# A change to a kernel

A Trainium2 kernel in raw Bass. Each change is traced through the code before it is run; then its result is given, and at the end why.

## The inputs

From the reference program:

~~~python
kernel_name = 'mk_xattn_ffn_d1_seqx_r4_dd53a2'
~~~

The reference program's inputs, by name, type and shape:

~~~text
x: float32 [16, 100, 256]
ctx_1024: float32 [16, 361, 256]
L0_xattn_q_w: float32 [256, 256]
L0_xattn_q_b: float32 [256]
L0_xattn_k_w: float32 [256, 256]
L0_xattn_k_b: float32 [256]
L0_xattn_v_w: float32 [256, 256]
L0_xattn_v_b: float32 [256]
L0_xattn_o_w: float32 [256, 256]
L0_xattn_o_b: float32 [256]
L0_ffn_router_w: float32 [8, 256]
L0_ffn_gate_w: float32 [8, 1024, 256]
L0_ffn_up_w: float32 [8, 1024, 256]
L0_ffn_down_w: float32 [8, 256, 1024]
~~~

## The kernel

This version passes the check below. Parts that the changes do not touch are left out, as marked.

~~~python
from contextlib import ExitStack
import numpy as np
import concourse.bass as bass
from concourse import mybir
F32 = mybir.dt.float32
F32R = mybir.dt.float32r
BF16 = mybir.dt.bfloat16
I32 = mybir.dt.int32
U32 = mybir.dt.uint32
ALU = mybir.AluOpType
ACT = mybir.ActivationFunctionType
AX = mybir.AxisListType
B, S, D = 16, 100, 256
H, DH, WINDOW = 16, 16, 64
E, FF, TOPK = 8, 1024, 2
EPS = 1e-5
TOK = B * S
P = 128
DC = D // P
HC = H // DC
FC = FF // P
NPAIR = B // 2
PT = 2 * S
QH = 4
NQ = 2 * H // QH
GRP = 4
ROWS = 112
TILE = GRP * ROWS
MAXT = -(-TOK // TILE)
REGION = (MAXT + 1) * TILE
RW = D + 1
MAXTILES = TOPK * TOK // TILE + E
NEG = -1e30
WT = DC * FF
WC = WT // 2
WCH = 6
WE = 3 * WT
FIELD = 6
assert MAXTILES < 1 << FIELD
C_ID, C_TRI, C_ONE, C_MASK = 0, 128, 256, 384
C_ROPE = C_MASK + S
C_PAR = C_ROPE + 4 * S
C_EXP = C_PAR + 2
C_BASE = C_EXP + E
C_THR = C_BASE + E
C_LT = C_THR + E * (MAXT - 1)
C_ALL = C_LT + (E + 1) * E
def shape_constants():
# ... lines 49 to 67 left out
    c[:, C_THR:C_LT] = np.tile(TILE * np.arange(1, MAXT), E)
# ... lines 69 to 73 left out
def build(nc, x, ctxT, wT, bT, brow, rwT, ffw, consts, rownum, padrows, out):
    ctx = ExitStack()
    with ctx:
        def sb(name, shape, dt=F32):
            return ctx.enter_context(nc.sbuf_tensor(name, shape, dt))
        def bank(name):
            return ctx.enter_context(nc.psum_tensor(name, [P, 512], F32))
        def sem(name):
            return ctx.enter_context(nc.semaphore(name))
        att_ctx = ctx.enter_context(ExitStack())
        def att_sb(name, shape, dt=F32):
            return att_ctx.enter_context(nc.sbuf_tensor(name, shape, dt))
        slots = nc.dram_tensor("slots", (E * REGION, RW), F32, kind="Internal").ap()
# ... lines 87 to 91 left out
        ones_bf = sb("ones_bf", [P, P], BF16)
        mask_bf = sb("mask_bf", [P, QH, S], BF16)
        attb = sb("attb", [P, 2, DC])
        biasrow = sb("biasrow", [S, 2, D])
# ... lines 96 to 101 left out
        rstd = sb("rstd", [S, 2])
        negmax = sb("negmax", [S, 4, QH])
        psums = sb("psums", [S, 2, H])
        rden = sb("rden", [S, 2, H])
# ... lines 106 to 122 left out
        before = sb("before", [S, 3, E], BF16)
# ... lines 124 to 151 left out
        qrot = att_sb("qrot", [P, 2, DC * 2, S])
        kblk = att_sb("kblk", [P, 2, DC, QH, PT])
        v_sb = att_sb("v_sb", [S, 2, 2, D])
        probs = att_sb("probs", [S, 3, QH, S])
        rdenx = att_sb("rdenx", [S, H, DH])
        probsT = att_sb("probsT", [S, 3, QH, S])
        rdenT = att_sb("rdenT", [P, DC, S])
        ev0 = att_sb("ev0", [P, DC, S])
# ... lines 160 to 177 left out
        b_o = bank("b_o")
        b_s = [bank(f"b_s{n}") for n in range(3)]
        b_pt = bank("b_pt")
        b_pv = bank("b_pv")
        b_gate = [b_s[0], b_s[1]]
        b_up = [b_s[2], b_pt]
        b_xt = [b_proj, b_pv]
        b_y = [b_o, b_small]
        wq, wk, wv, wo = (attw[:, n] for n in range(4))
        def tiles_of(engine, e):
            mask = (1 << FIELD) - 1
            word = engine.value_load(plan[0:1, bass.ds(e, 1)], min_val=0, max_val=(1 << 2 * FIELD) - 1)
            lo, hi = (engine.snap((word >> n * FIELD) & mask if n else word & mask) for n in range(2))
            return lo, hi, engine.snap((hi - 1) & mask)
        def wpart(w):
            return (w[:, 0:WT].rearrange("p (c f) -> p c f", c=DC),
                    w[:, WT:2 * WT].rearrange("p (c f) -> p c f", c=DC),
                    w[:, 2 * WT:3 * WT].rearrange("p (f d) -> p f d", d=D))
# ... lines 196 to 217 left out
        s_qrot = sem("s_qrot")
        s_s = sem("s_s")
        s_max = sem("s_max")
        s_p = sem("s_p")
        s_pT = sem("s_pT")
        s_pTc = sem("s_pTc")
# ... lines 224 to 274 left out
        def tokens(i):
            return slice(i * PT, (i + 1) * PT)
        @block.sync
        def _(sp):
            def load_rows(n, lo, hi):
                sp.dma_start(ctx_all[:, :, lo * PT:hi * PT], ctxT[:, :, lo * PT:hi * PT]).then_inc(s_ctx[n], 16)
                sp.dma_start(x_all[:, 2 * lo:2 * hi, :], x[2 * lo:2 * hi].rearrange("b s d -> s b d")
                             ).then_inc(s_x[n], 16)
# ... lines 283 to 286 left out
            def key_blocks(i):
                sp.wait_ge(s_krot, i + 1)
                if i >= 2:
                    sp.wait_ge(s_s, NQ * (i - 1))
                for c in range(DC):
                    for h in range(HC):
                        r = slice(h * DH, (h + 1) * DH)
                        sp.dma_start(kblk[r, i % 2, c, h % QH, :],
                                     krot[r, 2 * c:2 * c + 2, :].rearrange("p b s -> p (b s)")
                                     ).then_inc(s_kblk[c], 16)
            def store_x2(i):
                sp.wait_ge(s_x2, i + 1)
                sp.dma_start(out[tokens(i), :].rearrange("(b s) d -> s b d", b=2),
                             x_all[:, 2 * i:2 * i + 2, :]).then_inc(s_out, 16)
# ... lines 301 to 309 left out
            def write_tail(e):
                n = sp.value_load(counti[0:1, e:e + 1], min_val=0, max_val=TOK)
                row = nc.s_assert_within(n + e * REGION, 0, E * REGION - TILE)
                sp.dma_start(slots[bass.ds(row, TILE), :].rearrange("(p g) w -> p (g w)", g=GRP),
                             padrows.rearrange("(p g) w -> p (g w)", g=GRP)).then_inc(s_tails, 16)
# ... lines 315 to 344 left out
        def _(pe):
            def quad(n):
                return n // (H // QH), n % (H // QH)
            def scores(i, n):
                b, s = quad(n)
                c = s * QH // HC
                if n == 0:
                    pe.wait_ge(s_qrot, i + 1)
                if n in (0, HC // QH):
                    pe.wait_ge(s_kblk[c], 16 * HC * (i + 1))
                banks = []
                for m in range(2):
                    N = NQ * i + n + m
                    if N >= 3:
                        pe.wait_ge(s_p, N - 2)
                    banks.append(b_s[N % 3][0:S, 0:QH * S])
                    pe.matmul(banks[m], ident_bf[0:S, 0:S], mask_bf[0:S].rearrange("p h s -> p (h s)"),
                              start=True, stop=False)
                for m in range(2):
                    r = slice(m * P // 2, (m + 1) * P // 2)
                    pe.matmul(banks[m], qrot[r, i % 2, 2 * c + b, :],
                              kblk[r, i % 2, c, :, b * S:(b + 1) * S],
                              start=False, stop=True).then_inc(s_s, 1)
            def probs_transpose(N):
                pe.wait_ge(s_p, N + 1)
                if N:
                    pe.wait_ge(s_pTc, N)
                for h in range(QH):
                    m = pe.transpose(b_pt[0:S, h * S:(h + 1) * S], probs[:, N % 3, h, :], ident[0:S, 0:S])
                m.then_inc(s_pT, 1)
            def values(N):
                i, n = divmod(N, NQ)
                b, s = quad(n)
                c = s * QH // HC
                pe.wait_ge(s_pTc, N + 1)
                if n == 0:
                    pe.wait_ge(s_vc, i + 1)
                if s == 0 and 2 * i + b:
                    pe.wait_ge(s_att, 2 * i + b)
                for g in range(QH // 2):
                    j = (s * QH % HC) // 2 + g
                    m = pe.matmul(b_pv[32 * j:32 * j + 32, c * PT:(c + 1) * PT],
                                  v_sb[:, i % 2, b, c * P + 32 * j:c * P + 32 * j + 32],
# ... lines 388 to 390 left out
            def xn_transpose(i):
                if i == 0:
                    pe.wait_ge(s_cst, 16)
                    pe.wait_ge(s_setup, 4)
                pe.wait_ge(s_xn, i + 1)
                small_free()
                for b in range(2):
                    for c in range(DC):
                        m = pe.transpose(b_small[:, (2 * c + b) * S:(2 * c + b + 1) * S],
                                         xn[:, b, c * P:(c + 1) * P], ident[0:S, 0:S])
                m.then_inc(s_xnT, 1)
                small_use(s_xnTc, i + 1)
            last_small = []
            def small_free():
                if last_small:
                    pe.wait_ge(*last_small[0])
            def small_use(s, v):
                last_small[:] = [(s, v)]
            def project(i, w, rhs, done):
                for c in range(DC):
                    for k in range(DC):
                        m = pe.matmul(b_proj[:, c * PT:(c + 1) * PT], w[:, k, c * P:(c + 1) * P], rhs(k),
                                      start=(k == 0), stop=(k == DC - 1))
                m.then_inc(done, 1)
            def k_project(i):
                if i == 0:
                    pe.wait_ge(s_wk, 32)
                pe.wait_ge(s_ctx[min(i, 2)], 16)
                if i >= 1:
                    pe.wait_ge(s_vc, i)
                project(i, wk, lambda k: ctx_all[:, k, tokens(i)], s_k)
            def q_project(i):
                if i == 0:
                    pe.wait_ge(s_w, 16 * 5)
                pe.wait_ge(s_xnTc, i + 1)
                pe.wait_ge(s_kc, i + 1)
                project(i, wq, lambda k: xnT[:, k, :], s_q)
            def v_project(i):
                pe.wait_ge(s_qc, i + 1)
                for b in range(2):
                    for k in range(DC):
                        t = i * PT + b * S
                        m = pe.matmul(b_proj[0:S, b * D:(b + 1) * D], ctx_all[:, k, t:t + S], wv[:, k, :],
                                      start=(k == 0), stop=(k == DC - 1))
                m.then_inc(s_v, 1)
            def den_transpose(r):
                pe.wait_ge(s_rx, r + 1)
                small_free()
                for c in range(DC):
                    m = pe.transpose(b_small[:, c * S:(c + 1) * S],
                                     rdenx[:, c * HC:(c + 1) * HC, :].rearrange("p h d -> p (h d)"),
                                     ident[0:S, 0:S])
                m.then_inc(s_rT, 1)
                small_use(s_rTc, r + 1)
            def o_project(r):
                i, b = divmod(r, 2)
                pe.wait_ge(s_att, r + 1)
                if b == 0 and i:
                    pe.wait_ge(s_x2, i)
                for k in range(DC):
                    m = pe.matmul(b_o[0:S, b * D:(b + 1) * D], att[:, b, k, :], wo[:, k, :],
                                  start=(k == 0), stop=(k == DC - 1))
                m.then_inc(s_o, 1)
            def x2_transpose(i):
                pe.wait_ge(s_xr, i + 1)
                small_free()
                for b in range(2):
                    for c in range(DC):
                        m = pe.transpose(b_small[:, (2 * b + c) * S:(2 * b + c + 1) * S],
                                         xrow[:, i % 2, b, c * P:(c + 1) * P], ident[0:S, 0:S])
                m.then_inc(s_x2T, 1)
                small_use(s_x2Tc, i + 1)
            def route_logits(i):
                pe.wait_ge(s_x2Tc, i + 1)
                small_free()
                for b in range(2):
                    for c in range(DC):
                        m = pe.matmul(b_small[0:S, b * E:(b + 1) * E], xn2T[:, b, c, :], rw_sb[:, c, :],
                                      start=(c == 0), stop=(c == DC - 1))
                m.then_inc(s_lg, 1)
                small_use(s_lgc, i + 1)
            def ranks(i):
                pe.wait_ge(s_ch, i + 1)
                small_free()
                o = b_small[0:S, 0:2 * E]
                pe.matmul(o, tri_bf[0:S, 0:S], chosen[:, :, :].rearrange("p b e -> p (b e)"),
                          start=True, stop=False)
                pe.matmul(o, ones_bf[0:S, 0:S], before[:, 0:2, :].rearrange("p b e -> p (b e)"),
                          start=False, stop=True).then_inc(s_rk, 1)
                small_use(s_rkc, i + 1)
            for i in range(-1, NPAIR + 2):
                cur, nxt, prv, old = 0 <= i < NPAIR, i + 1 < NPAIR, 0 <= i - 1 < NPAIR, 0 <= i - 2
                for n in range(NQ):
                    N = NQ * i + n
                    for m in ((N - 4,) if n % 4 == 0 else (N - 3,) if n % 4 == 2 else ()):
                        if 0 <= m < NQ * NPAIR:
                            values(m)
                    if cur and n % 2 == 0:
                        scores(i, n)
                    if n == 5 and 0 <= i - 2 < NPAIR:
                        ranks(i - 2)
                    if n == 2 and prv:
                        den_transpose(2 * i - 1)
                    if n == 0 and 0 <= i - 2 < NPAIR:
                        x2_transpose(i - 2)
                    if n == 3 and nxt:
                        q_project(i + 1)
                    if 0 <= N - 2 < NQ * NPAIR:
                        probs_transpose(N - 2)
                    if n == 6 and cur:
                        den_transpose(2 * i)
                    if n == 0 and prv:
                        o_project(2 * i - 2)
                    if n == 6 and nxt:
                        v_project(i + 1)
                    if n == (0 if i < 0 else 1) and nxt:
                        k_project(i + 1)
                    if n == 1 and nxt:
                        xn_transpose(i + 1)
                    if n == 3 and prv:
                        o_project(2 * i - 1)
                    if n % 4 in (0, 1) and 0 <= N - 3 < NQ * NPAIR:
                        values(N - 3)
                    if n == 2 and 0 <= i - 2 < NPAIR:
                        route_logits(i - 2)
            pe.wait_ge(s_ch, NPAIR)
            small_free()
            pe.matmul(b_small[:, 0:E], ones_bf[0:S, :], before[:, 2, :],
                      start=True, stop=True).then_inc(s_cnt, 1)
            pe.wait_ge(s_wacc, 1)
            pe.matmul(b_o[:, 0:E], cst[0:S, C_ONE:C_ONE + P], wacc[:, :],
                      start=True, stop=True).then_inc(s_wsum, 1)
            def tile_transpose(t):
                pe.wait_ge(s_in, 16 * (t + 1))
                for c in range(DC):
                    for g in range(GRP):
                        m = pe.transpose(b_xt[c][:, g * ROWS:(g + 1) * ROWS], xin[:, g, c * P:(c + 1) * P],
                                         ident[0:ROWS, 0:ROWS])
                    m.then_inc(s_xt[c], 1)
            def hidden(par, t, f):
                cols = slice(f * P, (f + 1) * P)
                for which, banks, done in ((0, b_gate, s_gate), (1, b_up, s_up)):
                    wh, wl = wpart(w_hi[par])[which], wpart(w_lo[par])[which]
                    o = banks[f % 2][:, 0:TILE]
                    for c in range(DC):
                        if f == 0 and which == 0:
                            pe.wait_ge(s_xlo, DC * t + c + 1)
                        pe.matmul(o, wh[:, c, cols], x_hi[:, c, :], start=(c == 0), stop=False)
                        pe.matmul(o, wh[:, c, cols], x_lo[:, c, :], start=False, stop=False)
                        m = pe.matmul(o, wl[:, c, cols], x_hi[:, c, :], start=False, stop=(c == DC - 1))
                    m.then_inc(done, 1)
            def project_down(par, t, f, groups=range(GRP)):
                pe.wait_ge(s_hlo, FC * t + f + 1)
                if f == 0:
                    pe.wait_ge(s_y, 2 * t + 2)
                wh, wl = wpart(w_hi[par])[2], wpart(w_lo[par])[2]
                for g in groups:
                    o = b_y[g // 2][0:ROWS, g % 2 * D:(g % 2 + 1) * D]
                    for k, (left, right) in enumerate(((h_hi, wh), (h_hi, wl), (h_lo, wh))):
                        m = pe.matmul(o, left[:, f, g * ROWS:(g + 1) * ROWS], right[:, f, :],
                                      start=(f == 0 and k == 0 and g % 2 == 0), stop=(f == FC - 1 and k == 2),
                                      skip_group_check=True)
                    if f == FC - 1 and g % 2:
                        m.then_inc(s_down, 1)
            def block(t, par, last):
                for f in range(FC):
                    if f >= 2:
                        pe.wait_ge(s_h, FC * t + f - 1)
                    if f == FC - 1 and not last:
                        tile_transpose(t + 1)
                    hidden(par, t, f)
                    if f >= 3:
                        project_down(par, t, f - 3)
                for f in range(FC - 3, FC - 1):
                    project_down(par, t, f, range(3))
                project_down(par, t, FC - 1, range(2))
                for f in range(FC - 3, FC - 1):
                    project_down(par, t, f, (3,))
                project_down(par, t, FC - 1, range(2, GRP))
                if last:
                    tile_transpose(t + 1)
            pe.wait_ge(s_first, 1)
            tile_transpose(0)
            for e in range(E):
                lo, hi, _ = tiles_of(pe, e)
                pe.wait_ge(s_wlo, WCH * (e + 1))
                with pe.Fori(lo, hi) as t:
                    block(t, e % 2, e == E - 1)
        @block.scalar
        def _(act_e):
            a = act_e
            a.dma_start(attw[:, 1], wT[:, 1]).then_inc(s_wk, 16)
            a.dma_start(attb[:, :, :], bT).then_inc(s_wk, 16)
            a.dma_start(attw[:, 0], wT[:, 0]).then_inc(s_w, 16)
            a.dma_start(biasrow[:, :, :], brow).then_inc(s_w, 16)
            a.dma_start(attw[:, 2:4], wT[:, 2:4]).then_inc(s_w, 16)
            a.dma_start(rw_sb[:, :, :], rwT).then_inc(s_w, 16)
            a.dma_start(rows_sb[:, :], rownum).then_inc(s_w, 16)
            def evac_proj(i, which, ready, done):
                a.wait_ge(ready, i + 1)
                if i >= 1:
                    a.wait_ge(s_krot if which else s_qrot, i)
                for c in range(DC):
                    m = nc.scalar.activation(proj[:, which, 2 * c:2 * c + 2, :],
                                             b_proj[:, c * PT:(c + 1) * PT].rearrange("p (b s) -> p b s", b=2),
                                             ACT.Identity, bias=attb[:, which, c:c + 1])
                m.then_inc(done, 1)
            def den_copy(r):
                a.wait_ge(s_rT, r + 1)
                if r >= 1:
                    a.wait_ge(s_att, r)
                nc.scalar.copy(rdenT[:, :, :].rearrange("p c s -> p (c s)"),
                               b_small[:, 0:DC * S]).then_inc(s_rTc, 1)
            def xn_copy(i):
                a.wait_ge(s_xnT, i + 1)
                if i >= 1:
                    a.wait_ge(s_q, i)
                nc.scalar.copy(xnT[:, :, :].rearrange("p c t -> p (c t)"),
                               b_small[:, 0:DC * PT]).then_inc(s_xnTc, 1)
            def x2_copy(i):
                a.wait_ge(s_x2T, i + 1)
                if i >= 1:
                    a.wait_ge(s_lg, i)
                nc.scalar.copy(xn2T[:, :, :, :].rearrange("p b c s -> p (b c s)"),
                               b_small[:, 0:DC * PT]).then_inc(s_x2Tc, 1)
            def weights_high(e, par, k):
                a.wait_ge(s_raw[k], 16 * (e + 2))
                cols = slice(k * WC, (k + 1) * WC)
                nc.scalar.copy(w_hi[1 - par][:, cols], w_raw[:, cols]).then_inc(s_whi, 1)
            a.wait_ge(s_wk, 32)
            for i in range(-1, NPAIR + 2):
                cur, nxt, prv = 0 <= i < NPAIR, i + 1 < NPAIR, 0 <= i - 1 < NPAIR
                for n in range(NQ):
                    N = NQ * i + n
                    if n == 2 and prv:
                        den_copy(2 * i - 1)
                    if n == 6 and cur:
                        den_copy(2 * i)
                    if 0 <= N - 2 < NQ * NPAIR:
                        M = N - 2
                        a.wait_ge(s_pT, M + 1)
                        if M >= 3:
                            a.wait_ge(s_pv, M - 2)
                        nc.scalar.copy(probsT[:, M % 3].rearrange("p h s -> p (h s)"),
                                       b_pt[0:S, 0:QH * S]).then_inc(s_pTc, 1)
                    if n == 0 and i == NPAIR + 1:
                        for k in range(WCH):
                            weights_high(-1, 1, k)
                    if n == 0 and 0 <= i - 2 < NPAIR:
                        x2_copy(i - 2)
                    if n == 1 and i == 1:
                        for k in range(WCH):
                            a.dma_start(w_raw[:, k * WC:(k + 1) * WC],
                                        ffw[0][:, k * WC:(k + 1) * WC]).then_inc(s_raw[k], 16)
                    if cur:
                        a.wait_ge(s_max, N + 1)
                        if N >= 3:
                            a.wait_ge(s_pT, N - 2)
                        r = 2 * i + n // 4
                        if n % 4 == 0 and r >= 2:
                            a.wait_ge(s_rx, r - 1)
                        for h in range(QH):
                            k = n % 4 * QH + h
                            m = nc.scalar.activation(probs[:, N % 3, h, :], b_s[N % 3][0:S, h * S:(h + 1) * S],
                                                     ACT.Exp, bias=negmax[:, N % 4, h:h + 1],
                                                     accum_out=psums[:, r % 2, k:k + 1])
                        m.then_inc(s_p, 1)
                    if n == 1 and nxt:
                        xn_copy(i + 1)
                    if n == (0 if i < 0 else 1) and nxt:
                        evac_proj(i + 1, 1, s_k, s_kc)
                    if n == 2 and nxt:
                        evac_proj(i + 1, 0, s_q, s_qc)
            a.wait_ge(s_dl, 1)
            nc.scalar.activation(etop[:, :, :], delta[:, :, :], ACT.Exp).then_inc(s_et, 1)
            a.wait_ge(s_first, 1)
            def x_high(t):
                for c in range(DC):
                    a.wait_ge(s_xt[c], t + 1 + c)
                    nc.scalar.copy(x_hi[:, c, :], b_xt[c][:, 0:TILE]).then_inc(s_xhi, 1)
            def silu(t, f):
                a.wait_ge(s_gate, FC * t + f + 1)
                nc.scalar.activation(act[:, f % 2, :], b_gate[f % 2][:, 0:TILE], ACT.Silu).then_inc(s_act, 1)
            def hidden_high(t, f):
                a.wait_ge(s_h, FC * t + f + 1)
                nc.scalar.copy(h_hi[:, f, :], h_sb[:, f % 2, :]).then_inc(s_hhi, 1)
            def reload(e, k):
                a.wait_ge(s_wlo, WCH * (e + 1) + k + 1)
                a.dma_start(w_raw[:, k * WC:(k + 1) * WC],
                            ffw[e + 2][:, k * WC:(k + 1) * WC]).then_inc(s_raw[k], 16)
            def take_output(t, e):
                a.wait_ge(s_idnow, t + 1)
                a.wait_ge(s_mean, 1)
                for n in range(GRP // 2):
                    a.wait_ge(s_down, 2 * t + n + 1)
                    nc.scalar.activation(y_sb[:, 2 * n:2 * n + 2, :].rearrange("p g d -> p (g d)"),
                                         b_y[n][0:ROWS, :], ACT.Copy, scale=meanw[0:ROWS, e:e + 1]
                                         ).then_inc(s_y, 1)
            def step(t, e, par, split, again):
                for f in range(FC):
                    silu(t, f)
                    hidden_high(t, f)
                    if split and f < WCH:
                        weights_high(e, par, f)
                    if split and again and 1 <= f <= WCH:
                        reload(e, f - 1)
                if e == E - 1:
                    take_output(t, e)
                a.wait_ge(s_up, FC * (t + 1))
                x_high(t + 1)
                if e < E - 1:
                    take_output(t, e)
            def expert(e, par, again):
                lo, hi, end = tiles_of(a, e)
                step(lo, e, par, True, again)
                with a.If(end - lo), a.Fori(lo + 1, hi) as t:
                    step(t, e, par, False, False)
            def last_expert(e, par):
                lo, hi, _ = tiles_of(a, e)
                with a.Fori(lo, hi) as t:
                    step(t, e, par, False, False)
            x_high(0)
            for k in range(WCH):
                reload(-1, k)
            for e in range(E - 1):
                expert(e, e % 2, e + 2 < E)
            last_expert(E - 1, 1)
        @block.vector
        def _(v):
            V = nc.vector
            links = [0]
            def link(ins):
                links[0] += 1
                ins.then_inc(dve, 1)
                v.wait_ge(dve, links[0])
            def bc(ap, shape):
                return ap.to_broadcast(shape)
            link(V.memset(before[:, :, :], 0.0))
            def norm_stats(src, st, m, done):
                for b in range(2):
                    V.bn_stats(st[:, b, :], src[:, b, :]).then_inc(dve, 1)
                    links[0] += 1
                v.wait_ge(dve, links[0])
                for b in range(2):
                    ins = V.bn_aggr(m[:, b, :], st[:, b, :])
                ins.then_inc(done, 1)
            def xn_stats(i):
                v.wait_ge(s_x[min(i, 2)], 16)
                norm_stats(x_all[:, 2 * i:2 * i + 2, :], stats, mv, s_var)
            def xn_write(i):
                v.wait_ge(s_rstd, i + 1)
                if i:
                    v.wait_ge(s_xnT, i)
                for b in range(2):
                    ins = V.tensor_scalar(xn[:, b, :], x_all[:, 2 * i + b, :], mv[:, b, 0:1], rstd[:, b:b + 1],
                                          ALU.subtract, ALU.mult)
                ins.then_inc(s_xn, 1)
            rope = cst[:, C_ROPE:C_ROPE + 4 * S].rearrange("p (t s) -> p t s", t=4)
            def rotate(i, which, ready, o, done):
                v.wait_ge(ready, i + 1)
                src, sw = proj[:, which], swap[:, which]
                link(V.stream_shuffle(sw, src, [p ^ (DH // 2) for p in range(32)]))
                V.tensor_tensor(src, src, bc(rope[:, 2 * which:2 * which + 1, :], [P, 2 * DC, S]), ALU.mult)
                link(V.tensor_tensor(sw, sw, bc(rope[:, 2 * which + 1:2 * which + 2, :], [P, 2 * DC, S]), ALU.mult))
                V.tensor_tensor(o, src, sw, ALU.add).then_inc(done, 1)
            def k_rotate(i):
                if i:
                    for q in s_kblk:
                        v.wait_ge(q, 16 * HC * i)
                rotate(i, 1, s_kc, krot[:, :, :], s_krot)
            def q_rotate(i):
                if i >= 2:
                    v.wait_ge(s_s, NQ * (i - 1))
                rotate(i, 0, s_qc, qrot[:, i % 2], s_qrot)
            def v_write(i):
                v.wait_ge(s_v, i + 1)
                if i >= 2:
                    v.wait_ge(s_pv, NQ * (i - 1))
                V.tensor_tensor(v_sb[:, i % 2], b_proj[0:S, 0:2 * D].rearrange("p (b d) -> p b d", b=2),
                                bc(biasrow[:, 0:1, :], [S, 2, D]), ALU.add).then_inc(s_vc, 1)
            def den(r):
                v.wait_ge(s_p, 4 * r + 4)
                link(V.reciprocal(rden[:, r % 2, :], psums[:, r % 2, :]))
                if r:
                    v.wait_ge(s_rT, r)
                V.tensor_copy(rdenx[:, :, :], bc(rden[:, r % 2, :].unsqueeze(2), [S, H, DH])).then_inc(s_rx, 1)
            def attend(r):
                b = r % 2
                v.wait_ge(s_pv, 4 * r + 4)
                v.wait_ge(s_rTc, r + 1)
                pv = b_pv[:, 0:DC * PT].rearrange("p (c h s) -> p c h s", c=DC, h=2)
                V.scalar_tensor_tensor(out=ev0[:, :, :], in0=pv[:, :, 0, :], scalar=cst[:, C_PAR:C_PAR + 1],
                                       in1=rdenT[:, :, :], op0=ALU.mult, op1=ALU.mult)
                link(V.scalar_tensor_tensor(out=ev1[:, :, :], in0=pv[:, :, 1, :],
                                            scalar=cst[:, C_PAR + 1:C_PAR + 2],
                                            in1=rdenT[:, :, :], op0=ALU.mult, op1=ALU.mult))
                if r >= 2:
                    v.wait_ge(s_o, r - 1)
                V.tensor_tensor(att[:, b], ev0[:, :, :], ev1[:, :, :], ALU.add).then_inc(s_att, 1)
            def residual(i):
                v.wait_ge(s_o, 2 * i + 2)
                xs = x_all[:, 2 * i:2 * i + 2, :]
                v.wait_ge(s_xob, i + 1)
                ins = V.tensor_tensor(xs, b_o[0:S, 0:2 * D].rearrange("p (b d) -> p b d", b=2), xs, ALU.add)
                ins.then_inc(s_x2, 1)
                v.wait_ge(s_x2, i + 1)
                norm_stats(xs, stats2, mv2, s_var2)
            def rows_write(i):
                v.wait_ge(s_rstd2, i + 1)
                if i >= 2:
                    v.wait_ge(s_scat[i % 2], 16 * TOPK * 2 * (i // 2))
                for b in range(2):
                    V.tensor_copy(xrow[:, i % 2, b, D:RW].bitcast(I32), rows_sb[0:S, 2 * i + b:2 * i + b + 1])
                    ins = V.tensor_scalar(xrow[:, i % 2, b, 0:D], x_all[:, 2 * i + b, :], mv2[:, b, 0:1],
                                          rstd2[:, b:b + 1], ALU.subtract, ALU.mult)
                ins.then_inc(s_xr, 1)
            def choose(i):
                v.wait_ge(s_lg, i + 1)
                V.tensor_copy(logits[:, :, :].rearrange("p b e -> p (b e)"), b_small[0:S, 0:2 * E]).then_inc(s_lgc, 1)
                v.wait_ge(s_lgc, i + 1)
                for b in range(2):
                    V.max(top[:, i, b, :], logits[:, b, :]).then_inc(dve, 1)
                    links[0] += 1
                v.wait_ge(dve, links[0])
                for b in range(2):
                    V.max_index(topi[:, b, :], top[:, i, b, :], logits[:, b, :]).then_inc(dve, 1)
                    links[0] += 1
            def choose_masks(i):
                v.wait_ge(dve, links[0])
                link(V.tensor_copy(choice[:, :, :].rearrange("p k b -> p b k"), topi[:, :, 0:TOPK]))
                m = sel[:, i]
                V.tensor_copy(before[:, 0, :], before[:, 2, :])
                link(V.tensor_tensor(m, bc(cst[0:S, C_EXP:C_EXP + E].unsqueeze(1), [S, 4, E]),
                                     bc(choice[:, :, :].rearrange("p k b -> p (k b)").unsqueeze(2), [S, 4, E]),
                                     ALU.is_equal))
            def choose_counts(i):
                m = sel[:, i]
                link(V.tensor_tensor(chosen[:, :, :], m[:, 0:2, :], m[:, 2:4, :], ALU.add))
                link(V.tensor_tensor(before[:, 1, :], before[:, 0, :], chosen[:, 0, :], ALU.add))
                V.tensor_tensor(before[:, 2, :], before[:, 1, :], chosen[:, 1, :], ALU.add).then_inc(s_ch, 1)
            def places(i):
                v.wait_ge(s_rk, i + 1)
                V.tensor_tensor(place[:, :, :], b_small[0:S, 0:2 * E].rearrange("p (b e) -> p b e", b=2),
                                bc(cst[0:S, C_BASE:C_BASE + E].unsqueeze(1), [S, 2, E]), ALU.add
                                ).then_inc(s_rkc, 1)
                v.wait_ge(s_rkc, i + 1)
                m = sel[:, i]
                for k in range(TOPK):
                    ins = V.tensor_tensor(placed[:, 2 * k:2 * k + 2, :], m[:, 2 * k:2 * k + 2, :], place[:, :, :], ALU.mult)
                link(ins)
                link(V.tensor_reduce(dest[:, :], placed[:, :, :], AX.X, ALU.add))
                if i >= 2:
                    v.wait_ge(s_scat[i % 2], 16 * TOPK * 2 * (i // 2))
                V.tensor_copy(desti[:, i % 2, :], dest[:, :]).then_inc(s_dest, 1)
            def weights_low(e, par, k):
                v.wait_ge(s_whi, WCH * (e + 1) + k + 1)
                cols = slice(k * WC, (k + 1) * WC)
                V.tensor_tensor(w_lo[1 - par][:, cols], w_raw[:, cols], w_hi[1 - par][:, cols],
                                ALU.subtract).then_inc(s_wlo, 1)
            for n, free in enumerate((s_xt[DC - 1], s_id, s_y, s_y)):
                V.memset(credit[:, n:n + 1], 0.0).then_inc(free, 1)
            xn_stats(0)
            v.wait_ge(s_cst, 16)
            V.tensor_copy(ident_bf[:, :], cst[:, C_ID:C_ID + P]).then_inc(s_setup, 1)
            V.tensor_copy(tri_bf[:, :], cst[:, C_TRI:C_TRI + P]).then_inc(s_setup, 1)
            V.tensor_copy(ones_bf[:, :], cst[:, C_ONE:C_ONE + P]).then_inc(s_setup, 1)
            V.tensor_copy(mask_bf[:, :, :],
                          bc(cst[:, C_MASK:C_MASK + S].unsqueeze(1), [P, QH, S])).then_inc(s_setup, 1)
            for i in range(-1, NPAIR + 2):
                cur, nxt, prv, old = 0 <= i < NPAIR, i + 1 < NPAIR, 0 <= i - 1 < NPAIR, 0 <= i - 2
                for n in range(NQ):
                    N = NQ * i + n
                    if n == 3 and 0 <= i - 2 < NPAIR:
                        choose_masks(i - 2)
                    if cur:
                        v.wait_ge(s_s, N + 1)
                        if N >= 4:
                            v.wait_ge(s_p, N - 3)
                        V.tensor_reduce(negmax[:, N % 4, :],
                                        b_s[N % 3][0:S, 0:QH * S].rearrange("p (h s) -> p h s", h=QH),
                                        AX.X, ALU.max, negate=True).then_inc(s_max, 1)
                    if n == 0 and nxt:
                        xn_write(i + 1)
                    if n == 1 and prv:
                        den(2 * i - 1)
                    if n == 2 and prv:
                        attend(2 * i - 1)
                    if n == (0 if i < 0 else 2) and nxt:
                        k_rotate(i + 1)
                    if n == 0 and i == NPAIR + 1:
                        for k in range(2):
                            weights_low(-1, 1, k)
                    if n == 2 and 0 <= i - 2 < NPAIR:
                        choose(i - 2)
                    if n == 3 and 0 <= i - 2 < NPAIR:
                        choose_counts(i - 2)
                    if n == 4 and prv:
                        residual(i - 1)
                    if n == 5 and cur:
                        den(2 * i)
                    if n == 5 and 0 <= i - 2 < NPAIR:
                        places(i - 2)
                    if n == 5 and nxt:
                        q_rotate(i + 1)
                    if n == 6 and cur:
                        attend(2 * i)
                    if n == 6 and prv:
                        rows_write(i - 1)
                    if n == 7 and nxt:
                        if i < 0:
                            v.wait_ge(s_w, 16 * 5)
                        v_write(i + 1)
                    if n == 7 and i + 2 < NPAIR:
                        xn_stats(i + 2)
            V.tensor_tensor(delta[:, :, :].rearrange("p k t -> p t k"),
                            top[:, :, :, 0:TOPK].rearrange("p i b k -> p (i b) k"),
                            bc(top[:, :, :, 0:1].rearrange("p i b k -> p (i b) k"), [S, B, TOPK]),
                            ALU.subtract).then_inc(s_dl, 1)
            v.wait_ge(s_cnt, 1)
            link(V.tensor_copy(cnt[:, :], b_small[:, 0:E]))
            V.tensor_copy(counti[:, :], cnt[0:1, :]).then_inc(s_tail, 1)
            link(V.tensor_tensor(over[:, :, :], bc(cnt[0:1, :].unsqueeze(2), [1, E, MAXT - 1]),
                                 cst[0:1, C_THR:C_LT].rearrange("p (e j) -> p e j", e=E), ALU.is_gt))
            link(V.tensor_reduce(ntile[:, :], over[:, :, :], AX.X, ALU.add))
            link(V.tensor_scalar(ntile1[:, :], ntile[:, :], 1.0, None, ALU.add))
            link(V.tensor_tensor(upto[:, :, :], bc(ntile1[:, :].unsqueeze(1), [1, E + 1, E]),
                                 cst[0:1, C_LT:C_ALL].rearrange("p (j e) -> p j e", e=E), ALU.mult))
            link(V.tensor_reduce(first_f[:, :], upto[:, :, :], AX.X, ALU.add))
            V.tensor_copy(first[:, :], first_f[:, :])
            V.scalar_tensor_tensor(out=plan[:, :], in0=first_f[:, 1:E + 1], scalar=float(1 << FIELD),
                                   in1=first_f[:, 0:E], op0=ALU.mult, op1=ALU.add).then_inc(s_first, 1)
            link(V.tensor_scalar(cnt1[:, :], cnt[:, :], 1.0, None, ALU.max))
            link(V.reciprocal(crec[:, :], cnt1[:, :]))
            v.wait_ge(s_et, 1)
            link(V.tensor_tensor(esum[:, :], etop[:, 0, :], etop[:, 1, :], ALU.add))
            link(V.reciprocal(erec[:, :], esum[:, :]))
            link(V.tensor_tensor(wtop[:, :, :], etop[:, :, :], bc(erec[:, :].unsqueeze(1), [S, TOPK, B]), ALU.mult))
            for k in range(TOPK):
                ins = V.tensor_tensor(wsel[:, :, 2 * k:2 * k + 2, :], sel[:, :, 2 * k:2 * k + 2, :],
                                      bc(wtop[:, k, :].rearrange("p (i b) -> p i b", b=2).unsqueeze(3),
                                         [S, NPAIR, 2, E]), ALU.mult)
            link(ins)
            V.tensor_reduce(wacc[:, :], wsel[:, :, :, :].rearrange("p i k e -> p e (i k)"), AX.X,
                            ALU.add).then_inc(s_wacc, 1)
            v.wait_ge(s_wsum, 1)
            V.tensor_tensor(meanw[:, :], b_o[:, 0:E], crec[:, :], ALU.mult).then_inc(s_mean, 1)
            for k in range(2, WCH):
                weights_low(-1, 1, k)
            v.wait_ge(s_first, 1)
            def x_low(t):
                for c in range(DC):
                    v.wait_ge(s_xhi, DC * t + c + 1)
                    V.tensor_tensor(x_lo[:, c, :], b_xt[c][:, 0:TILE], x_hi[:, c, :], ALU.subtract).then_inc(s_xlo, 1)
            def take_ids(t):
                v.wait_ge(s_in, 16 * (t + 1))
                V.tensor_copy(idnext[:, :], xin[:, :, D:RW].rearrange("p g w -> p (g w)").bitcast(I32)
                              ).then_inc(s_id, 1)
            def gated(t, f):
                v.wait_ge(s_up, FC * t + f + 1)
                v.wait_ge(s_act, FC * t + f + 1)
                V.tensor_tensor(h_sb[:, f % 2, :], b_up[f % 2][:, 0:TILE], act[:, f % 2, :], ALU.mult).then_inc(s_h, 1)
            def hidden_low(t, f):
                v.wait_ge(s_hhi, FC * t + f + 1)
                V.tensor_tensor(h_lo[:, f, :], h_sb[:, f % 2, :], h_hi[:, f, :], ALU.subtract).then_inc(s_hlo, 1)
            def step(t, e, par, split):
                for f in range(FC):
                    gated(t, f)
                    hidden_low(t, f)
                    if split and f < WCH:
                        weights_low(e, par, f)
                    if f == FC - 2:
                        v.wait_ge(s_idnow, t + 1)
                        take_ids(t + 1)
                x_low(t + 1)
            def expert(e, par):
                lo, hi, end = tiles_of(v, e)
                step(lo, e, par, True)
                with v.If(end - lo), v.Fori(lo + 1, hi) as t:
                    step(t, e, par, False)
            def last_expert(e, par):
                lo, hi, _ = tiles_of(v, e)
                with v.Fori(lo, hi) as t:
                    step(t, e, par, False)
            x_low(0)
            take_ids(0)
            for e in range(E - 1):
                expert(e, e % 2)
            last_expert(E - 1, 1)
        @block.gpsimd
        def _(g):
            G = nc.gpsimd
            G.memset(eps_exp[:, :], -0.5).then_inc(s_zero, 1)
            G.memset(kblk[:, :, :, :, :].rearrange("p a c h t -> p (a c h t)"), 0.0).then_inc(s_zero, 1)
            ps = [0]
            def inverse_deviation(i, var, m, v_e, o, done, used):
                g.wait_ge(var, i + 1)
                if i:
                    g.wait_ge(used, i)
                G.tensor_scalar(v_e[:, :], m[:, :, 1], EPS, None, ALU.add).then_inc(pool_self, 1)
                ps[0] += 1
                g.wait_ge(pool_self, ps[0])
                G.tensor_tensor(o[:, :], v_e[:, :], eps_exp[0:S, :], ALU.pow).then_inc(done, 1)
            def scatter(i):
                g.wait_ge(s_dest, i + 1)
                for k in range(TOPK):
                    for b in range(2):
                        c = 2 * k + b
                        G.indirect_dma_start(slots, bass.IndirectOffsetOnAxis(desti[:, i % 2, c:c + 1], 0),
                                             xrow[:, i % 2, b, :], None).then_inc(s_scat[i % 2], 16)
# ... lines 1000 to 1037 left out
def kernel(**inputs):
    import concourse.bacc as _bacc
    from concourse.bass_utils import run_bass_kernel_spmd as _run
    def arr(n):
        return np.asarray(inputs[n])
    def chunks(w):
        t = np.swapaxes(w, -1, -2)
        t = t.reshape(t.shape[:-2] + (t.shape[-2] // P, P, t.shape[-1]))
        return np.ascontiguousarray(np.swapaxes(t, -3, -2))
# ... lines 1047 to 1057 left out
    args = [nc.dram_tensor(f"in_{k}", a.shape, mybir.dt.from_np(a.dtype), kind="ExternalInput").ap()
            for k, a in host.items()]
    out = nc.dram_tensor("out_0", (TOK + TILE, D), F32, kind="ExternalOutput").ap()
# ... lines 1061 to 1064 left out
~~~

## The check

Each version is built for the chip and then run in the instruction-level simulator with its race detector on. The run must end, and the outputs must be finite and agree with the reference within bounds. A version can fail by a data race, a semaphore race, a deadlock, NaN or inf, wrong values, a read of memory that it has not written, or a refusal by the build. The simulator fills memory that was never written with NaN and refuses most reads of bytes that still belong to an earlier tile. The race detector takes semaphore waits and drains, with what follows from them, as order. Queue order serves between TensorE's matmuls and transposes, except in the row-tile case below; on another engine it does not order a compute instruction's write after an earlier compute instruction's read, whatever the distance. It also counts as data races, when nothing orders them, two engines on one PSUM bank and 32-partition quadrant, reads included; two matmuls from different row tiles of one tiling mode into one bank and quadrant; and two Pool instructions in which different Q7 cores both read or both write the same 16 partitions, the cores being counted from each operand's start partition. A wait on an engine's compute instruction covers its earlier compute instructions. Most reads of SBUF or PSUM bytes last written under another tensor's name are refused, padding included.

## Change 1, to the kernel above

~~~diff
--- before.py
+++ after.py
@@ -503,7 +503,7 @@
                         o_project(2 * i - 2)
                     if n == 6 and nxt:
                         v_project(i + 1)
-                    if n == (0 if i < 0 else 1) and nxt:
+                    if n == 0 and nxt:
                         k_project(i + 1)
                     if n == 1 and nxt:
                         xn_transpose(i + 1)
@@ -657,7 +657,7 @@
                         m.then_inc(s_p, 1)
                     if n == 1 and nxt:
                         xn_copy(i + 1)
-                    if n == (0 if i < 0 else 1) and nxt:
+                    if n == 0 and nxt:
                         evac_proj(i + 1, 1, s_k, s_kc)
                     if n == 2 and nxt:
                         evac_proj(i + 1, 0, s_q, s_qc)
@@ -862,12 +862,12 @@
                     N = NQ * i + n
                     if n == 3 and 0 <= i - 2 < NPAIR:
                         choose_masks(i - 2)
-                    if cur:
-                        v.wait_ge(s_s, N + 1)
-                        if N >= 4:
-                            v.wait_ge(s_p, N - 3)
-                        V.tensor_reduce(negmax[:, N % 4, :],
-                                        b_s[N % 3][0:S, 0:QH * S].rearrange("p (h s) -> p h s", h=QH),
+                    for M in (N, N + 1) if cur and n % 2 == 0 else ():
+                        v.wait_ge(s_s, M + 1)
+                        if M >= 4:
+                            v.wait_ge(s_p, M - 3)
+                        V.tensor_reduce(negmax[:, M % 4, :],
+                                        b_s[M % 3][0:S, 0:QH * S].rearrange("p (h s) -> p h s", h=QH),
                                         AX.X, ALU.max, negate=True).then_inc(s_max, 1)
                     if n == 0 and nxt:
                         xn_write(i + 1)
@@ -875,7 +875,7 @@
                         den(2 * i - 1)
                     if n == 2 and prv:
                         attend(2 * i - 1)
-                    if n == (0 if i < 0 else 2) and nxt:
+                    if n == (0 if i < 0 else 1) and nxt:
                         k_rotate(i + 1)
                     if n == 0 and i == NPAIR + 1:
                         for k in range(2):
@@ -888,10 +888,10 @@
                         residual(i - 1)
                     if n == 5 and cur:
                         den(2 * i)
-                    if n == 5 and 0 <= i - 2 < NPAIR:
-                        places(i - 2)
                     if n == 5 and nxt:
                         q_rotate(i + 1)
+                    if n == 6 and 0 <= i - 2 < NPAIR:
+                        places(i - 2)
                     if n == 6 and cur:
                         attend(2 * i)
                     if n == 6 and prv:
~~~

### Trace

1. Hunks in order.
 - PE: `k_project(i + 1)` moves from n = 1 to n = 0 for i ≥ 0. It touches b_proj, s_vc, s_ctx and s_k.
 - ACT: `evac_proj(i + 1, 1, s_k, s_kc)` moves from n = 1 to n = 0. It touches proj[:, 1], b_proj, s_krot and s_kc.
 - Vector: the max reductions for N and N+1 both run at even n. They touch negmax[M % 4], b_s[M % 3], s_s, s_p and s_max.
 - Vector: `k_rotate(i + 1)` moves from n = 2 to n = 1, so ahead of attend(2i-1). It touches swap[:, 1], krot, s_kblk and s_krot.
 - Vector: `places(i - 2)` moves from n = 5 to n = 6, behind q_rotate and ahead of attend(2i). It touches b_small, s_rk, s_rkc, desti and s_dest.

2. Pair of reductions, first trip i = 0, n = 0: M = 0 waits s_s ≥ 1 and M = 1 waits s_s ≥ 2. `scores(0, 0)` emits both increments, as `for m in range(2)` does at every even n. At n = 2, M = 2 and 3 wait s_s ≥ 3 and 4. At n = 4, M = 4 waits s_p ≥ 1 and M = 5 waits s_p ≥ 2. In the middle, i = 3 and n = 6: M = 30, 31 wait s_s ≥ 31, 32 and s_p ≥ 27, 28. Last, i = 7 and n = 6: M = 62, 63, s_s ≥ 63, 64. The total is 64, the same as before. At i = -1 and i ≥ 8 the tuple is `()`.

3. Does the early reduction overwrite a negmax slot still read? Slot M % 4 was last read by exp(M-4), whose s_p count is M-3. `v.wait_ge(s_p, M - 3)` is exactly that.

4. Can Vector meet another engine in a b_s bank? For M = 5 the bank is 2. PE wrote it after `pe.wait_ge(s_p, N - 2)` = 3, so exp(2) had left it. Exp(5) waits s_max ≥ 6. While ACT reads bank 4 % 3 = 1, Vector reads bank 2. PE's next write there, N = 8, waits s_p ≥ 6, and exp(5) followed the reduction. The two row tiles (m = 0, 1) write different banks. The s_s increment of M comes from the last matmul into its bank.

5. Can the lookahead wait close a cycle? The scores of 8i+2, 8i+3 need s_p ≥ 8i+1, which is exp(8i), which needs s_max ≥ 8i+1 from n = 0. The scores of 8i+4, 8i+5 need exp(8i+2), whose reduction was issued at n = 2. Nothing asks Vector for later work.

6. k_project at PE (i, 0). For i = 0, k_project(1) waits s_vc ≥ 1, which is v_write(0) at Vector (-1, 7). For i = 6, k_project(7) waits s_vc ≥ 7, v_write(6) at Vector (5, 7). This also frees b_proj, since v_write is its last reader. Ahead of it on PE, o_project(2i-2) needs attend(2i-2) from (i-1, 6) and s_x2 ≥ i-1 from residual(i-2) at (i-1, 4). x2_transpose(i-2) needs s_xr ≥ i-1 from rows_write(i-2) at (i-1, 6). values(8i-4) needs s_att ≥ 2i-1. All come from earlier trips. q_project(i+1) still waits s_kc ≥ i+2 before reusing b_proj.

7. evac at ACT (i, 0) waits s_k ≥ i+2, from PE (i, 0). Before it on ACT stand the probsT copy 8i-2, x2_copy(i-2) and exp(8i). Their producers on PE (probs_transpose, x2_transpose, scores) all precede k_project. Overwriting proj[:, 1] is guarded by s_krot ≥ i+1, whose add ends k_rotate(i) at Vector (i-1, 1).

8. k_rotate(i+1) at Vector (i, 1). It waits both s_kblk ≥ 128(i+1), s_kc ≥ i+2. The DMAs of key_blocks(i) need s_krot ≥ i+1 and, for i ≥ 2, s_s ≥ 8(i-1), scores already reduced. scores(i, 0) needed half of that batch anyway. Does it starve scores(i, 2)? The full count has been reached before s_krot ≥ i+2 lets the next batch start, so no foreign increment can satisfy PE's `pe.wait_ge(s_kblk[c], ...)`. The next batch's kblk slot (i+1) % 2 needs s_s ≥ 8i, all scores of pair i-1. The swap rewrite follows the old add, since s_kc ≥ i+2 comes from an ACT evac that waited for s_krot ≥ i+1. The SP loop between these helpers is left out; no conclusion rests on it.

9. Order at Vector (i, 1) to (i, 2): den(2i-1) waits s_p ≥ 8i and s_rT ≥ 2i-1, from the past. Then k_rotate needs ACT (i, 0). At n = 2, the reductions need scores(i, 2), which sits behind values(8i-1). That needs s_pTc ≥ 8i, from ACT (i, 1), where exp(8i+1) is ready because of the pair at n = 0. xn_copy there needs xn_transpose from PE (i, 1), served by xn_write at Vector (i, 0). attend(2i-1) needs s_rTc ≥ 2i: den_transpose at PE (i, 2), den_copy at ACT (i, 2). No edge points forward.

10. places at n = 6. ranks at PE (i, 5) sets s_rk ≥ i-1 after s_ch from Vector (i, 3). den_transpose(2i) at PE (i, 6) calls small_free, now waiting s_rkc from Vector (i, 6). Is something on Vector ahead of places waiting on that transpose? The pair M = 8i+6, 8i+7 waits on scores(i, 6), issued before den_transpose(2i). Those scores need s_p ≥ 8i+5, exp(8i+4) at ACT (i, 4). attend(2i), which needs s_rTc ≥ 2i+1, is printed after places. Had the order been reversed, it would hang; it is not.

11. b_small: places reads it after s_rk, and PE writes again only after s_rkc, so no bank clash. ACT den_copy(2i) follows s_rT. q_rotate at n = 5 needs only s_qc ≥ i+2 from ACT (i, 2), and old s_s.

12. Pool: scatter(i-2) gets s_dest later. Its loop is left out. residual (n = 4) still precedes places, and rows_write(i-1) still follows it, so Pool-served waits around places keep their order. desti is guarded by s_scat.

13. Did the dropped odd-n waits cover a same-engine overwrite on Vector? xn_stats(i+2) at n = 7 rewrites mv read by xn_write(i+1). The s_s wait at n = 4 or 6 follows PE's xn_transpose, which waited s_xn, so it is covered. rden[r % 2] in den(r): s_p ≥ 4r+4 includes an exp behind s_rx ≥ r-1. ev0 and ev1: s_rTc follows `a.wait_ge(s_att, r)`. chosen and before[:, 0:2] rewritten at the next n = 3: places waited s_rk. dest and placed: later link waits cover them. before[:, 2] read in choose_masks: links in places follow its s_ch write.

14. Drain at i = 9: places(7) runs at n = 6 and its s_rkc = 8 frees b_small for the count matmul. weights_low(-1, 1, k) at n = 0 is unaffected.

15. Weighing: no fault found. The riskiest access is the reduction of N+1 ahead of exp(N), closed by `v.wait_ge(s_p, M - 3)` with the paired s_s increments. The riskiest order, places against den_transpose(2i), is closed by places standing before attend(2i). The forecast is a pass.

Verdict before the run: it passes the check (chance of passing: 90 in 100).

### Result

The version passed the check. It also gave the right result on a Trainium2 chip.

## Why change 1 passed

A near version deadlocked:

~~~text
DeadlockException: Deadlock detected!
simulate(): machine quiescent with 27 timeline(s) still parked — deadlock:
  Core 0: DVE waits for ACT, ACT waits for PE, PE waits for DVE.
  The program has branches, so an instruction said to be still to come may never run.
  Core 0: DVE is stuck at I-6745 (TensorScalarPtr, kernel.py:782): s_rTc (Sem136) is 4 and must be >= 5. ACT I-4408 (TensorCopy, kernel.py:602) would add 1, but comes 1 instruction after I-4407, where ACT is stuck; 11 more instructions would add to it.
  Core 0: ACT is stuck at I-4407 (EventSemaphore, just before kernel.py:602): s_rT (Sem135)
~~~

From that version to this one:

~~~diff
--- before.py
+++ after.py
@@ -891,8 +891,8 @@
                     if n == 5 and nxt:
                         q_rotate(i + 1)
+                    if n == 6 and 0 <= i - 2 < NPAIR:
+                        places(i - 2)
                     if n == 6 and cur:
                         attend(2 * i)
-                    if n == 6 and 0 <= i - 2 < NPAIR:
-                        places(i - 2)
                     if n == 6 and prv:
                         rows_write(i - 1)
~~~

The easiest place to break was b_small, once `places(i - 2)` moved to n = 6, the trip where PE issues `den_transpose(2 * i)`. That transpose calls `small_free()`. After `ranks(i - 2)` this means `s_rkc` ≥ i - 1, which only `places(i - 2)` raises. `attend(2 * i)` in turn waits `v.wait_ge(s_rTc, r + 1)`, which needs `den_copy(2 * i)` and so that same transpose. The code's rule is that Vector's queue is in order, so `places` must stand before `attend(2 * i)`. Here it does.

The near version swaps the two. At i = 2, `attend(4)` waits for `s_rTc` ≥ 5. The message shows it at 4, with ACT parked just before the copy on `s_rT`. PE's own wait is cut off in the message; it is likely `s_rkc` ≥ 1, since `places(0)` is behind `attend(4)`. That matches "DVE waits for ACT, ACT waits for PE, PE waits for DVE". i = 2 is the first trip with a `places` call.

The paired reductions hold too. `v.wait_ge(s_p, M - 3)` frees the negmax slot, and `scores` raises `s_s` twice at each even n. The moved key projection asks, besides its `s_ctx` load, only for `s_vc` ≥ i + 1, raised at the end of the previous trip.

The trace in hindsight. Step 10 decided it: it names the `den_transpose(2i)`, `s_rkc`, `attend(2i)` cycle and says "Had the order been reversed, it would hang", which the near run shows. One slip, in step 7: "k_rotate(i) at Vector (i-1, 1)" fails for i = 0, where `k_rotate(0)` runs at (-1, 0); the guard holds either way. The other counts hold when recomputed, among them `s_s` 64, `s_kblk` 128(i+1), `s_rk` ≥ i-1 and `s_rkc` = 8. Steps 8 and 12 touch left-out SP and Pool loops; the pass settles those doubts for the simulator, and the chip run gave the right result.

To carry over. When a step that releases a shared PSUM bank is moved later on an in-order engine, check that it still stands before any wait on that engine whose producer needs the bank free.
